# A change to a kernel

A Trainium2 kernel in raw Bass. Each change is traced through the code before it is run; then its result is given, and at the end why.

## The kernel

This version passes the check below. Parts that the changes do not touch are left out, as marked.

~~~python
from contextlib import ExitStack
import concourse.bass as bass
from concourse import mybir
F32 = mybir.dt.float32
I32 = mybir.dt.int32
ALU = mybir.AluOpType
ACT = mybir.ActivationFunctionType
AX = mybir.AxisListType
RMAX = bass.bass_isa.ReduceOp.max
P = 128
B, S, D = 64, 64, 256
TOK = B * S
CTX = 256
DH = D // P
BLK = 512
SUB = BLK // P
NBLK = TOK // BLK
LN_EPS = 1e-5
CELL_EPS = 1e-6
def rows(start, size):
    return bass.ds(start, size)
# ... lines 22 to 25 left out
    def sb(self, name, shape, dt=F32):
        return self.ctx.enter_context(self.nc.sbuf_tensor(f"{self.stage}_{name}", shape, dt))
    def ps(self, name, shape):
        return self.ctx.enter_context(self.nc.psum_tensor(f"{self.stage}_{name}", shape, F32))
    def sem(self, name):
        self.sems.append(self.nc.alloc_semaphore(f"{self.stage}_{name}"))
        return self.sems[-1]
# ... lines 33 to 52 left out
    def __init__(self, mem, const, bank_pair, name="", eps="eps"):
        self.ident, self.mhalf, self.eps = const["ident"], const["mhalf"], const[eps]
# ... lines 55 to 66 left out
        self.turned = mem.sem(name + "turned")
# ... lines 68 to 111 left out
def block_rows(x):
    return x.rearrange("(s p) d -> p s d", p=P)
def stage_masked_attention(nc, mem, const, x_in, ctx_in, mask_in, W_q, b_q, W_k, b_k, W_v, b_v, W_o, b_o, x_out):
    HEADS, DIM = 16, 16
    HALF_HEADS = P // DIM
    PAIRS = HEADS // 2
    KT = CTX // P
    UNITS = TOK // P
    STEPS = PAIRS
    PER_BATCH = STEPS // 2
    ROW, ROWS = 4, 2 * DIM
    GROUPS = 2 * DH
    SCALE = DIM ** -0.5
    SHUT = 1e20 * SCALE
    HI, LO = 0, 1
    PASSES = ((HI, HI), (HI, LO), (LO, HI))
    F32R = mybir.dt.float32r
    ident, mhalf = const["ident"], const["mhalf"]
# ... lines 130 to 152 left out
    xnT = mem.sb("xnT", [P, DH, P])
    w_kv = mem.sb("w_kv", [P, 2, 2, DH, D], F32R)
    ctxT = mem.sb("ctxT", [P, 2, DH, 2 * CTX], F32R)
    qT = mem.sb("qT", [P, 2, DH, 2, S], F32R)
# ... lines 157 to 159 left out
    prob = mem.sb("prob", [P, 2, PAIRS, CTX])
    row_min = mem.sb("row_min", [P, 2, PAIRS])
    ones = mem.sb("ones", [P, ROWS])
    probT = mem.sb("probT", [P, PER_BATCH, 2, KT, P])
    parity = mem.sb("parity", [P, 2])
    o_sb = mem.sb("o", [P, 2, DH, 2, S])
    oT = mem.sb("oT", [P, DH, P])
# ... lines 167 to 170 left out
    w_lo = mem.sem("w_lo")
# ... lines 172 to 186 left out
    q_hi = mem.sem("q_hi")
# ... lines 188 to 196 left out
    exp_done = mem.sem("exp_done")
    turn_ready = mem.sem("turn_ready")
# ... lines 199 to 201 left out
    inv_ready = mem.sem("inv_ready")
# ... lines 203 to 206 left out
    y_ready = mem.sem("y_ready")
    y_stored = [mem.sem(f"y_stored{i}") for i in range(2)]
    block = mem.block()
    W_LOADS = 8
    Q, K, V, O = range(4)
# ... lines 212 to 325 left out
    def _(pe):
# ... lines 327 to 396 left out
        def turn_probs(u, t):
            g = u * STEPS + t
            b, s = t // PER_BATCH, t % PER_BATCH
            pe.wait_ge(exp_done, g + 1)
            if t > 0 or positive(u):
                pe.wait_ge(turn_copied, g)
            for i in range(2):
                for kt in range(KT):
                    mm = pe.transpose(turn[:, (i * KT + kt) * P:(i * KT + kt + 1) * P], prob[:, b, s * 2 + i, kt * P:(kt + 1) * P], ident[:, :])
            mm.then_inc(turn_ready, 1)
        def attend(u, k, j):
# ... lines 408 to 413 left out
            for what in (VALUE, SUM):
                at = (what * DH + hf) * P
# ... lines 416 to 478 left out
    def _(act):
# ... lines 480 to 495 left out
        def copy_q(v_):
# ... lines 497 to 499 left out
            for oh in range(DH):
                ins = act.activation(qT[:, HI, oh].rearrange("p b q -> p (b q)"), ring[1][:, oh * P:(oh + 1) * P], ACT.Identity, bias=bias[:, Q, oh:oh + 1])
# ... lines 502 to 508 left out
        def exp(u, t):
            b, s = t // PER_BATCH, t % PER_BATCH
            act.wait_ge(min_found, u * STEPS + t + 1)
            for i in range(2):
                p = s * 2 + i
                ins = act.activation(prob[:, b, p, :], prob[:, b, p, :], ACT.Exp, bias=row_min[:, b, p:p + 1], scale=-1.0)
            ins.then_inc(exp_done, 1)
# ... lines 516 to 520 left out
        def store(u, k):
            act.wait_ge(y_ready, u + 1)
            act.dma_start(x_out[rows(u * P, P), :], x_res[:, k, :]).then_inc(y_stored[k], 16)
# ... lines 524 to 569 left out
        for k in range(2):
            act.wait_ge(y_stored[k], 16 * (UNITS // 2))
    @block.vector
    def _(dve):
# ... lines 574 to 581 left out
        def find_min(u, k, t):
            g = u * STEPS + t
            b, s = t // PER_BATCH, t % PER_BATCH
            if s == 0:
                if b == 0:
                    dve.wait_ge(shut_ready, u + 1)
                if positive(u):
                    dve.wait_ge(turn_ready, (u - 1) * STEPS + (b + 1) * PER_BATCH)
                dve.wait_ge(score_ready, u * 2 + b + 1)
                dve.memset(score_cell[:, :], 0.0)
            for i in range(2):
                p = s * 2 + i
                ins = dve.tensor_tensor_reduce(prob[:, b, p, :], score[p % ROW][:, p // ROW * CTX:(p // ROW + 1) * CTX],
                                               shut[:, k, b].rearrange("p t r -> p (t r)"), 1.0, 3.4e38, ALU.add, ALU.min,
                                               row_min[:, b, p:p + 1])
            ins.then_inc(min_found, 1)
        def copy_turned(u, t):
            dve.wait_ge(turn_ready, u * STEPS + t + 1)
            if t >= PER_BATCH or positive(u):
                dve.wait_ge(heads_ready, u * GROUPS + t // 2 - 1)
            dve.tensor_copy(probT[:, t % PER_BATCH].rearrange("p i k q -> p (i k q)"), turn[:, :]).then_inc(turn_copied, 1)
        def low(dst, src, hi):
            return dve.tensor_tensor(dst, src, hi.bitcast(F32), ALU.subtract)
        def low_biased(dst, src, b, hi):
            return dve.scalar_tensor_tensor(dst, src, b, hi.bitcast(F32), ALU.add, ALU.subtract)
        def q_lo(v_):
            dve.wait_ge(q_hi, v_ + 1)
            for oh in range(DH):
                lo, hi = (qT[:, part, oh].rearrange("p b q -> p (b q)") for part in (LO, HI))
                ins = low_biased(lo, ring[1][:, oh * P:(oh + 1) * P], bias[:, Q, oh:oh + 1], hi)
            ins.then_inc(q_copied, 1)
        def k_lo(v_, k, oh):
            dve.wait_ge(k_hi, v_ * DH + oh + 1)
            low_biased(kT[:, k, LO, oh, :], ring[oh][:, :], bias[:, K, oh:oh + 1], kT[:, k, HI, oh, :]).then_inc(k_copied, 1)
        def ctx_lo(v_, h):
            dve.wait_ge(ctx_hi, v_ * DH + h + 1)
            low(ctxT[:, LO, h, :], ring[h][:, :], ctxT[:, HI, h, :]).then_inc(in_copied, 1)
        def pick(u, b):
# ... lines 620 to 623 left out
            for what in (VALUE, SUM):
                ins = dve.tensor_scalar(o_sb[:, what, :, b, :], src[:, what, :, 0, :], parity[:, 0:1], None, ALU.mult)
            ins.then_inc(o_picked, 1)
            dve.wait_ge(o_picked, u * 4 + b * 2 + 1)
            for what in (VALUE, SUM):
                ins = dve.scalar_tensor_tensor(o_sb[:, what, :, b, :], src[:, what, :, 1, :], parity[:, 1:2], o_sb[:, what, :, b, :],
                                               ALU.mult, ALU.add)
            ins.then_inc(o_picked, 1)
        def invert(u):
            dve.wait_ge(o_picked, (u + 1) * 4)
            sums = o_sb[:, SUM].rearrange("p h b q -> p (h b q)")
            dve.reciprocal(sums, sums).then_inc(inv_ready, 1)
        def finish(u, k):
            dve.wait_ge(bias_added, u + 1)
            dve.wait_ge(y_mm, u + 2)
            dve.tensor_tensor(x_res[:, k, :], ring[0][:, 0:D], x_res[:, k, :], ALU.add).then_inc(y_ready, 1)
# ... lines 640 to 668 left out
        dve.tensor_reduce(parity[:, :], head_mask[:, :].rearrange("p (r o) -> p o r", o=2), AX.X, ALU.add).then_inc(prep_step, 1)
# ... lines 670 to 672 left out
        low(w_kv[:, :, LO].rearrange(merge), wT[:, K:V + 1].rearrange(merge), w_kv[:, :, HI].rearrange(merge)).then_inc(w_lo, 1)
        for h in range(DH):
            ctx_lo(0, h)
        dve.tensor_copy(oT[:, :, :], bias[:, V, :].unsqueeze(2).to_broadcast([P, DH, P])).then_inc(prep_step, 1)
        q_lo(0)
        dve.wait_ge(y_mm, 1)
        dve.tensor_tensor(out_bias[:, :], heads[:, 0:D], out_bias[:, :], ALU.add).then_inc(prep_step, 1)
# ... lines 680 to 689 left out
def stage_wide_attention(nc, mem, const, x_in, context, W_q, W_k, W_v, W_out, b_out, x_out):
    CD = context.shape[2]
    KEYS = context.shape[0] * context.shape[1]
    HEADS, DIM = W_q.shape[1] // P, P
    KB = KEYS // P
    CP, CT = CD // 2, 2
    SHARP = 1.5 * DIM ** -0.5
    HALF = BLK // 2
    UNITS = HEADS * NBLK
    POOL_BIASES = NBLK - SUB
    FIRST_QUERY, FIRST_SCORES = 2, (4, 5)
    W_LOADS = 4 * 16
    KV = 4
# ... lines 703 to 712 stand in the diff
    cT = mem.sb("cT", [CP, CT, KEYS])
    out_bias = mem.sb("out_bias", [P, D])
    w_qo = mem.sb("w_qo", [P, 2, 2 * D])
# ... lines 716 to 730 stand in the diff
    mean_var = mem.sb("mean_var", [P, NBLK * SUB, 2])
    var_eps = mem.sb("var_eps", [P, NBLK * SUB])
    neg_mean = mem.sb("neg_mean", [P, NBLK * SUB])
    rstd = mem.sb("rstd", [P, NBLK * SUB])
    shift = mem.sb("shift", [P, NBLK * SUB])
    c_loaded = mem.sem("c_loaded")
# ... lines 737 to 751 left out
    w_lo = mem.sem("w_lo")
    kv_ready = mem.sem("kv_ready")
    kv_hi = mem.sem("kv_hi")
    kv_lo = mem.sem("kv_lo")
    q_ready = mem.sem("q_ready")
    q_hi = mem.sem("q_hi")
    q_lo = mem.sem("q_lo")
    score_ready = mem.sem("score_ready")
    max_found = mem.sem("max_found")
# ... lines 761 to 770 stand in the diff
    y_ready = mem.sem("y_ready")
    y_added = mem.sem("y_added")
    y_stored = mem.sem("y_stored")
    block = mem.block()
    def walk(eng, unit):
        def head(pair, par, last):
            with eng.Fori(0, NBLK // 2 - 1) as i:
                for j in (1, 2):
                    unit(pair, par, i * 2 + j, j % 2, "mid")
            unit(pair, par, NBLK - 1, 1, "last" if last else "close")
# ... lines 781 to 783 left out
        with eng.Fori(0, HEADS // 2 - 1) as pair:
            head(pair, 0, False)
            head(pair, 1, False)
        head(HEADS // 2 - 1, 0, False)
        head(HEADS // 2 - 1, 1, True)
    def head_and_unit(pair, par, n):
        h = pair * 2 + par
        return h, h * NBLK + n
    def kv_dst(par, i, part):
        if i < 2:
            return kT[:, par, part, i * 512:(i + 1) * 512]
# ... lines 795 to 804 stand in the diff
            col = rows((pair * 2 + par) * DIM, DIM)
            for at, w in ((0, W_k), (1, W_v)):
                sp.dma_start(w_kv[:, par, at, :, :], w[:, col].rearrange("(t p) i -> p t i", p=CP)).then_inc(w_loaded[par], 16)
            sp.dma_start(w_qo[:, par, 0:D].rearrange("p (t i) -> p t i", i=DIM),
                         W_q[:, col].rearrange("(t p) i -> p t i", p=P)).then_inc(w_loaded[par], 16)
            sp.dma_start(w_qo[:, par, D:2 * D], W_out[col, :]).then_inc(w_loaded[par], 16)
        sp.dma_start(c_sb, context.rearrange("b m c -> (b m) c").rearrange("(t p) c -> p t c", p=P)).then_inc(c_loaded, 16)
# ... lines 812 to 829 stand in the diff
        def rstd_of(n):
            at = slice(n * SUB, (n + 1) * SUB)
            pool.wait_ge(var_ready, n + 1)
            pool.tensor_scalar(neg_mean[:, at], mean_var[:, at, 0], -1.0, None, ALU.mult).then_inc(var_step, 1)
            pool.tensor_tensor(var_eps[:, at], mean_var[:, at, 1], const["eps"][:, 0:SUB], ALU.add).then_inc(var_step, 1)
            pool.wait_ge(var_step, n * 3 + 2)
            pool.tensor_tensor(rstd[:, at], var_eps[:, at], const["mhalf"][:, 0:SUB], ALU.pow).then_inc(var_step, 1)
            pool.wait_ge(var_step, n * 3 + 3)
            pool.tensor_tensor(shift[:, at], neg_mean[:, at], rstd[:, at], ALU.mult).then_inc(shift_ready, 1)
        def add_bias(n):
# ... lines 840 to 860 stand in the diff
            if i < 2:
                for c in range(CT):
                    mm = pe.matmul(bank, w_kv[:, par, 0, c, :], cT[:, c, i * 512:(i + 1) * 512], start=(c == 0), stop=(c == CT - 1))
            else:
                for k in range(KB // 2):
                    kb = (i - 2) * (KB // 2) + k
                    for c in range(CT):
                        mm = pe.matmul(bank[:, k * DIM:(k + 1) * DIM], cT[:, c, kb * P:(kb + 1) * P], w_kv[:, par, 1, c, :],
                                       start=(c == 0), stop=(c == CT - 1))
            mm.then_inc(kv_ready, 1)
# ... lines 871 to 877 stand in the diff
            for half in range(KEYS // 512):
                for i, (a, b) in enumerate(PASSES):
# ... lines 880 to 903 stand in the diff
        def project_out(half, hf, par):
            pe.wait_ge(o_lo, half + 1)
            for s in range(2):
                for i, (a, b) in enumerate(PASSES):
                    mm = pe.matmul(misc_ps[:, s * D:(s + 1) * D], oT[:, hf, a, s * P:(s + 1) * P], w_qo_split[:, par, b, D:2 * D],
                                   start=(i == 0), stop=(i == 2))
            mm.then_inc(y_ready, 1)
        def unit(pair, par, n, u_par, edge):
            h, u = head_and_unit(pair, par, n)
            g = u * SUB
# ... lines 914 to 924 stand in the diff
                    if s == 2:
                        pe.wait_ge(q_lo, u + 2)
# ... lines 927 to 946 stand in the diff
                        pe.wait_ge(w_lo, h + 2)
                    query(behind, 0 if edge == "close" else n + 1)
        pe.wait_ge(c_loaded, 16)
        for c in range(CT):
            for i in range(KEYS // 512):
                for t in range(4):
                    mm = pe.transpose(score[0:CP, c, (i * 4 + t) * P:(i * 4 + t + 1) * P], c_sb[:, i * 4 + t, c * CP:(c + 1) * CP],
                                      ident[:, :])
                mm.then_inc(c_turned, 1)
        pe.wait_ge(c_copied, CT * (KEYS // 512))
        pe.wait_ge(w_loaded[0], W_LOADS)
        for i in range(KV):
            kv(0, i, first_bank(i))
        for n in range(NBLK):
            pe.wait_ge(xn_ready, n + 1)
            for t in range(DH):
                if n:
                    pe.wait_ge(xn_lo, (n - 1) * DH + t + 1)
# ... lines 965 to 983 stand in the diff
            project_out(half, hf, 1)
    @block.scalar
    def _(act):
        def weights_hi(head, par):
# ... lines 988 to 1024 stand in the diff
            act.activation(cT[:, c, at:at + 512], score[0:CP, c, at:at + 512], ACT.Copy).then_inc(c_copied, 1)
        def normalise(n):
            act.wait_ge(shift_ready, n + 1)
            if n >= 2:
                act.wait_ge(xn_turned, (n - 1) * DH)
            for s in range(SUB):
                at = n * SUB + s
                ins = act.activation(xn[:, n % 2, s, :], x_all[:, at, :], ACT.Identity, bias=shift[:, at:at + 1], scale=rstd[:, at:at + 1])
            ins.then_inc(xn_ready, 1)
# ... lines 1034 to 1051 stand in the diff
    @block.vector
    def _(dve):
        def low(dst, src, hi):
            return dve.tensor_tensor(dst, src, hi.bitcast(F32), ALU.subtract)
        def weights_lo(count, par):
            dve.wait_ge(w_hi, count)
# ... lines 1058 to 1105 stand in the diff
                        dve.wait_ge(xn_ready, NBLK)
                    x = x_all[:, (POOL_BIASES + s) * SUB:(POOL_BIASES + s + 1) * SUB, :]
                    dve.tensor_tensor(x, x, out_bias[:, :].unsqueeze(1).to_broadcast([P, SUB, D]), ALU.add).then_inc(bias_added, 1)
            if edge == "first":
                dve.wait_ge(bias_added, NBLK)
        def turned_lo(n):
            for t in range(DH):
                dve.wait_ge(xn_hi, n * DH + t + 1)
                block = slice(n * BLK, (n + 1) * BLK)
                low(xnT[:, LO, t, block], turn_ps[t][:, :], xnT[:, HI, t, block]).then_inc(xn_lo, 1)
        def stats_of(n):
            dve.wait_ge(x_loaded[n], 16)
            for s in range(n * SUB, (n + 1) * SUB):
                ins = dve.bn_stats(stats[:, s, :], x_all[:, s, :])
            ins.then_inc(stats_ready, 1)
            dve.wait_ge(stats_ready, n + 1)
# ... lines 1122 to 1146 stand in the diff
    EDGES = W_e.shape[0]
    ROW = HEADS // DH
    GROUPS = SUB * DH
    SCALE = DIM ** -0.5
    ITER = NBLK // 2
    ident = const["ident"]
    edge, source = [], []
# ... lines 1154 to 1162 left out
    HI, LO = 0, 1
    PASSES = ((HI, HI), (HI, LO), (LO, HI))
    F32R = mybir.dt.float32r
    MAT = DH * D
# ... lines 1167 to 1189 left out
    qT = mem.sb("qT", [P, DH, BLK])
    kT = mem.sb("kT", [P, DH, BLK])
    v = mem.sb("v", [P, 2, SUB, 2, P])
    prob = mem.sb("prob", [P, 2, ROW, BLK])
    row_max = mem.sb("row_max", [P, ROW, GROUPS])
    row_sum = mem.sb("row_sum", [P, ROW, GROUPS])
    inv_sum = mem.sb("inv_sum", [P, ROW, GROUPS])
    probT = mem.sb("probT", [P, ROW, BLK])
    oT = mem.sb("oT", [P, 2, DH, BLK], F32R)
# ... lines 1199 to 1232 left out
    exp_done = mem.sem("exp_done")
    summed = mem.sem("summed")
    inv_ready = mem.sem("inv_ready")
    prob_ready = mem.sem("prob_ready")
    res_ready = mem.sem("res_ready")
    z_step = mem.sem("z_step")
    y_ready = mem.sem("y_ready")
    y_stored = [mem.sem(f"y_stored{i}") for i in range(2)]
# ... lines 1241 to 1248 left out
    def raw_w(c, m):
        buf, at = (raw_places[0], m) if c % 2 == 0 else (raw_places[1 + m // 4], m % 4)
# ... lines 1251 to 1257 left out
    def half(h):
# ... lines 1259 to 1269 left out
    PROJ_ROUND = (2 * NODES - 2) * PROJ_SLOT + 2 * PROJ_LAST
# ... lines 1271 to 1291 left out
    def _(sp):
# ... lines 1293 to 1297 left out
        sp.dma_start(x_ln[:, :, :], block_rows(x_in[0:BLK, :])).then_inc(x_loaded, 16)
# ... lines 1299 to 1333 left out
    def _(pe):
# ... lines 1335 to 1339 left out
        for c in range(NODES):
            raw_here(pe, c)
            for f in range(3):
# ... lines 1343 to 1350 left out
                for oh in range(DH):
                    at = n * DH + oh
# ... lines 1353 to 1402 left out
        def scores(use, proj):
# ... lines 1404 to 1415 left out
        def turn_probs(use, a, r, X):
            pe.wait_ge(prob_ready, a * ROW + r + 1)
            dst = ring_bank(use + T_AT + r, T_AT + r)
            for s in range(SUB):
                mm = pe.transpose(dst[:, s * P:(s + 1) * P], prob[:, X, r, s * P:(s + 1) * P], ident[:, :])
            mm.then_inc(ring_ready, 1)
# ... lines 1422 to 1445 left out
        def add_output(a):
            for ih in range(DH):
                pe.wait_ge(attended_lo, a * DH + ih + 1)
                for oh in range(DH):
                    for j, (a_, b_) in enumerate(PASSES):
                        mm = pe.matmul(acc[oh][:, :], weight(a_, OUT_AT, ih, half(oh)), oT[:, b_, ih, :], start=False,
                                       stop=(ih == DH - 1 and j == 2))
                    if ih == DH - 1:
                        mm.then_inc(acc_ready, 1)
# ... lines 1455 to 1561 left out
        def exp(a, r, X):
            act.wait_ge(subtracted, a * ROW + r + 1)
            act.activation(prob[:, X, r, :], prob[:, X, r, :], ACT.Exp, scale=SCALE).then_inc(exp_done, 1)
# ... lines 1565 to 1578 left out
        def store(i, X):
            act.wait_ge(y_ready, i * 2 + X + 1)
            act.dma_start(block_rows(x_out[rows((i * 2 + X) * BLK, BLK), :]), x_res[:, X]).then_inc(y_stored[X], 16)
# ... lines 1582 to 1641 left out
    def _(dve):
# ... lines 1643 to 1648 left out
        def low(dst, src, hi, bias=None):
            if bias is None:
                return dve.tensor_tensor(dst, src, hi.bitcast(F32), ALU.subtract)
            return dve.scalar_tensor_tensor(dst, src, bias, hi.bitcast(F32), ALU.add, ALU.subtract)
# ... lines 1653 to 1731 left out
        def body(i, last):
            for c, X in slots():
# ... lines 1734 to 1764 left out
                if c in (3, 4) and X == 0 and not last:
                    Y = c - 3
# ... lines 1767 to 1771 left out
def stage_context_attention(nc, mem, const, x_in, ctx_in, x_out):
    PAIR = 2 * S
    UNITS = TOK // PAIR
    NBUF = 8
    KT = CTX // P
    ident, mhalf = const["ident"], const["mhalf"]
# ... lines 1778 to 1785 left out
    xnT = mem.sb("xnT", [P, 2, DH, P])
    ctxT = mem.sb("ctxT", [P, 2, DH, 2 * CTX])
    row_max = mem.sb("row_max", [P, 2])
    neg_max = mem.sb("neg_max", [P, 2])
    prob = mem.sb("prob", [P, 2, CTX])
    row_sum = mem.sb("row_sum", [P, 2])
    inv_sum = mem.sb("inv_sum", [P, 2])
    probT = mem.sb("probT", [P, 2, KT, P])
# ... lines 1794 to 1805 left out
    turned = mem.sem("turned")
# ... lines 1807 to 1810 left out
    max_ready = mem.sem("max_ready")
    exp_done = mem.sem("exp_done")
# ... lines 1813 to 1815 left out
    inv_ready = mem.sem("inv_ready")
    y_ready = mem.sem("y_ready")
    y_stored = [mem.sem(f"y_stored{i}") for i in range(2)]
# ... lines 1819 to 1841 left out
        def store(u, k):
            pool.wait_ge(var_ready, u + 1)
            pool.tensor_tensor(var_eps[:, k % 2, :], mean_var[:, k, 1:2], const["eps"][:, 0:1], ALU.add).then_inc(eps_added, 1)
            pool.wait_ge(eps_added, u + 1)
            pool.tensor_tensor(rstd[:, k, :], var_eps[:, k % 2, :], mhalf[:, 0:1], ALU.pow).then_inc(rstd_ready, 1)
# ... lines 1847 to 1875 left out
        def turn_probs(u, k):
            j = k % 2
            pe.wait_ge(exp_done, u + 1)
            if exists(u, k, -1):
                pe.wait_ge(probT_copied, u)
            for t in range(KT):
                mm = pe.transpose(probT_ps[:, t * P:(t + 1) * P], prob[:, j, t * P:(t + 1) * P], ident[:, :])
            mm.then_inc(probT_ready, 1)
        def attend(u, k):
            j = k % 2
            pe.wait_ge(probT_copied, u + 1)
            if exists(u, k, -1):
                pe.wait_ge(y_ready, u)
            for b in range(2):
                for t in range(KT):
                    mm = pe.matmul(out_ps[b * S:(b + 1) * S, 0:D], probT[:, j, t, b * S:(b + 1) * S],
                                   ctx_sb[:, k, b, t, :], start=(t == 0), stop=(t == KT - 1))
            mm.then_inc(out_ready, 1)
# ... lines 1894 to 1924 left out
        def exp(u, k):
            j = k % 2
            act.wait_ge(max_ready, u + 1)
            if exists(u, k, -2):
                act.wait_ge(probT_ready, u - 1)
                act.wait_ge(inv_ready, u - 1)
            act.activation(prob[:, j, :], score[j][:, 0:CTX], ACT.Exp, bias=neg_max[:, j:j + 1],
                           accum_out=row_sum[:, j:j + 1]).then_inc(exp_done, 1)
# ... lines 1933 to 1940 left out
        def store(u, k):
            act.wait_ge(y_ready, u + 1)
            act.dma_start(x_out[rows(u * PAIR, PAIR), :], y_sb[:, k % 2, :]).then_inc(y_stored[k % 2], 16)
# ... lines 1944 to 1968 left out
        def find_max(u, k):
            j = k % 2
            dve.wait_ge(score_ready, u + 1)
            dve.tensor_reduce(row_max[:, j:j + 1], score[j][:, 0:CTX], AX.X, ALU.max).then_inc(max_found, 1)
            dve.wait_ge(max_found, u + 1)
            if exists(u, k, -2):
                dve.wait_ge(exp_done, u - 1)
            dve.tensor_scalar(neg_max[:, j:j + 1], row_max[:, j:j + 1], -1.0, None, ALU.mult).then_inc(max_ready, 1)
# ... lines 1977 to 2006 left out
    ident = const["ident"]
    bank = [mem.ps(f"bank{i}", [P, 512]) for i in range(8)]
# ... lines 2009 to 2025 left out
    x_all = mem.sb("x_all", [P, NBLK * SUB, D])
    xnT = mem.sb("xnT", [P, 2, DH, BLK])
# ... lines 2028 to 2046 left out
    y_ready = mem.sem("y_ready")
    y_stored = mem.sem("y_stored")
# ... lines 2049 to 2145 left out
        def store(n):
            act.wait_ge(y_ready, (n + 1) * 2)
            act.dma_start(block_rows(x_out[rows(n * BLK, BLK), :]), of_block(n)).then_inc(y_stored, 16)
# ... lines 2149 to 2179 left out
        def stats_of(n):
            if isinstance(n, int) and n < EARLY:
                dve.wait_ge(x_loaded[n], 16)
            else:
                dve.wait_ge(rest_loaded, 16)
            norm.vector_stats(dve, n, of_block(n))
# ... lines 2186 to 2219 left out
def stage_ffn(nc, mem, const, x_in, W_fc, b_fc, A_fc, B_fc, W_proj, b_proj, A_proj, B_proj, x_out):
    F = W_fc.shape[0]
    R = A_fc.shape[0]
# ... lines 2223 to 2227 left out
    HI, LO = 0, 1
    PASSES = ((HI, HI), (HI, LO), (LO, HI))
    F32R = mybir.dt.float32r
    ident = const["ident"]
    bank = [mem.ps(f"bank{i}", [P, 512]) for i in range(8)]
# ... lines 2233 to 2245 left out
    scale = mem.sb("scale", [P, 2])
    inv_scale = mem.sb("inv_scale", [P, 2])
    x_all = mem.sb("x_all", [P, NBLK * SUB, D])
    w_split = {"fc": mem.sb("ws_fc", [P, 2, DH, F], F32R), "proj": mem.sb("ws_proj", [P, 2, FT, D], F32R)}
    xnT = mem.sb("xnT", [P, 2, DH, BLK], F32R)
# ... lines 2251 to 2266 left out
    w_lo = mem.sem("w_lo")
# ... lines 2268 to 2272 left out
    y_ready = mem.sem("y_ready")
    y_stored = mem.sem("y_stored")
# ... lines 2275 to 2303 left out
    TURNS = list(turns())
# ... lines 2305 to 2431 left out
        def store(n, j, first, last):
            act.wait_ge(y_ready, (n + 1) * 2)
            act.dma_start(block_rows(x_out[rows(n * BLK, BLK), :]), of_block(n)).then_inc(y_stored, 16)
# ... lines 2435 to 2457 left out
        def find_max(m):
            dve.wait_ge(w_loaded[NAMES[m]], 16)
            dve.tensor_reduce(amax[:, m:m + 1], flat(w[NAMES[m]]), AX.X, ALU.max, apply_absolute_value=True).then_inc(max_found, 1)
# ... lines 2461 to 2483 left out
        def low(dst, src, hi):
            return dve.tensor_tensor(dst, src, hi.bitcast(F32), ALU.subtract)
# ... lines 2486 to 2540 left out
        mem = Memory(nc, outer, "const")
        const = {"ident": mem.sb("ident", [P, P])} | {n: mem.sb(n, [P, 8]) for n in ("mhalf", "eps", "eps_cell")}
# ... lines 2543 to 2560 left out
~~~

## The check

Each version is built for the chip and then run in the instruction-level simulator with its race detector on. The run must end, and the outputs must be finite and agree with the reference within bounds. A version can fail by a data race, a semaphore race, a deadlock, NaN or inf, wrong values, a read of memory that it has not written, or a refusal by the build. The simulator fills memory that was never written with NaN and refuses most reads of bytes that still belong to an earlier tile.

## Change 1, to the kernel above

~~~diff
--- before.py
+++ after.py
@@ -703,10 +703,14 @@
     HI, LO = 0, 1
     PASSES = ((HI, HI), (HI, LO), (LO, HI))
     F32R = mybir.dt.float32r
+    F16 = mybir.dt.float16
+    LIFT = 15 * 0.6931471805599453
+    V_TOP = 2.0 ** 14
     ident = const["ident"]
     score = mem.ps("score", [P, 2, KEYS])
     turn_ps = [mem.ps(f"turn{i}", [P, 512]) for i in range(2)]
     pv_ps = mem.ps("pv", [P, 2, HALF])
+    kv_ps, query_ps = turn_ps
     misc_ps = mem.ps("misc", [P, 512])
     x_all = mem.sb("x_all", [P, NBLK * SUB, D])
     xnT = mem.sb("xnT", [P, 2, DH, TOK], F32R)
@@ -716,15 +720,22 @@
     w_qo_split = mem.sb("w_qo_split", [P, 2, 2, 2 * D], F32R)
     w_kv = mem.sb("w_kv", [CP, 2, 2, CT, DIM])
     kT = mem.sb("kT", [P, 2, 2, KEYS], F32R)
-    v = mem.sb("v", [P, 2, 2, KB, DIM], F32R)
+    v = mem.sb("v", [P, 2, 2, KB, DIM], F16)
     qT = mem.sb("qT", [P, 2, 2, BLK], F32R)
     row_max = mem.sb("row_max", [P, 2])
     neg_max = mem.sb("neg_max", [P, 2])
-    row_sum = mem.sb("row_sum", [P, 2])
-    inv_sum = mem.sb("inv_sum", [P, 2])
+    row_sum = mem.sb("row_sum", [P, 2, SUB])
+    inv_sum = mem.sb("inv_sum", [P, 2, SUB])
     prob = mem.sb("prob", [P, 2, KEYS])
-    probT = mem.sb("probT", [P, 2, 2, KB, HALF], F32R)
+    parts = mem.sb("parts", [P, 2, 2 * KEYS], F16)
+    probT = mem.sb("probT", [P, 2, 2, 2, 2 * KB, P], F16)
+    top = mem.sb("top", [P, 2])
+    all_top = mem.sb("all_top", [P, 2])
+    bound = mem.sb("bound", [P, 1])
+    v_down = mem.sb("v_down", [P, 1])
+    v_up = mem.sb("v_up", [P, 1])
     oT = mem.sb("oT", [P, 2, 2, HALF], F32R)
+    w_v_all = probT[0:CP, 0, 0].rearrange("p s k q -> p (s k q)").bitcast(F32).rearrange("p (t i) -> p t i", t=CT)
     c_sb = x_all[:, NBLK * SUB - KB:NBLK * SUB, 0:CD]
     xn = prob[:, :, :].rearrange("p x (s d) -> p x s d", d=D)
     stats = mem.sb("stats", [P, NBLK * SUB, 6])
@@ -761,10 +772,14 @@
     max_ready = mem.sem("max_ready")
     exp_done = mem.sem("exp_done")
     inv_ready = mem.sem("inv_ready")
-    prob_ready = mem.sem("prob_ready")
-    turn_ready = mem.sem("turn_ready")
-    turn_hi = mem.sem("turn_hi")
-    turn_lo = mem.sem("turn_lo")
+    part_hi = mem.sem("part_hi")
+    part_lo = mem.sem("part_lo")
+    turned = [mem.sem(f"turned{s}") for s in range(SUB)]
+    w_v_loaded = mem.sem("w_v_loaded")
+    top_set = mem.sem("top_set")
+    top_found = mem.sem("top_found")
+    top_shared = mem.sem("top_shared")
+    v_scaled = mem.sem("v_scaled")
     pv_ready = mem.sem("pv_ready")
     o_hi = mem.sem("o_hi")
     o_lo = mem.sem("o_lo")
@@ -795,10 +810,6 @@
         return v[:, par, part, (i - 2) * (KB // 2):(i - 1) * (KB // 2), :].rearrange("p k d -> p (k d)")
     def first_bank(i):
         return score[:, i // 2, i % 2 * 512:(i % 2 + 1) * 512]
-    def turned_dst(s, bank, part):
-        return probT[:, s // 2, part, bank * (KB // 2):(bank + 1) * (KB // 2), s % 2 * P:(s % 2 + 1) * P]
-    def turned_src(bank):
-        return turn_ps[bank][:, :].rearrange("p (k q) -> p k q", q=P)
     @block.sync
     def _(sp):
         def weights(pair, par):
@@ -812,18 +823,39 @@
         for n in range(NBLK):
             if (n + 1) * SUB > NBLK * SUB - KB:
                 sp.wait_ge(c_turned, CT * (KEYS // 512))
+                sp.wait_ge(top_found, 1)
             sp.dma_start(x_all[:, n * SUB:(n + 1) * SUB, :], block_rows(x_in[n * BLK:(n + 1) * BLK, :])).then_inc(x_loaded[n], 16)
             if n == 0:
                 weights(0, 0)
                 sp.dma_start(out_bias[:, :], b_out.partition_broadcast(P)).then_inc(bias_loaded, 16)
+            if n == 1:
+                sp.dma_start(w_v_all, W_v.rearrange("(t p) i -> p t i", p=CP)).then_inc(w_v_loaded, 16)
         weights(0, 1)
-        with sp.Fori(1, HEADS // 2) as pair:
-            for par in range(2):
-                sp.wait_ge(y_ready, (pair * 2 + par - 1) * (2 * NBLK))
-                weights(pair, par)
-        with sp.Fori(0, NBLK) as n:
+        def turn_probs(u, u_par, s):
+            hf = s // 2
+            sp.wait_ge(part_lo, u * SUB + s + 1)
+            if u >= 1:
+                sp.wait_ge(turned[s], u * 16)
+                sp.wait_ge(pv_ready, u * 2 - 1 + hf)
+            sp.dma_start_transpose(out=probT[:, u_par, hf, s % 2], in_=parts[:, s % 2, :]).then_inc(turned[s], 16)
+        def unit(pair, par, n, u_par, edge):
+            h, u = head_and_unit(pair, par, n)
+            for s in range(SUB):
+                turn_probs(u, u_par, s)
+            if edge == "close" and h + 2 < HEADS:
+                sp.wait_ge(w_lo, h + 1)
+                sp.wait_ge(kv_lo, (h + 1) * KV)
+                weights(pair + 1, par)
+            if h == HEADS - 1 and n >= 2:
+                store(n - 2)
+        def store(n):
             sp.wait_ge(y_added, n * 2 + ((HEADS - 1) * NBLK + 1) * 2)
-            sp.dma_start(block_rows(x_out[rows(n * BLK, BLK), :]), x_all[:, rows(n * SUB, SUB), :]).then_inc(y_stored, 16)
+            sp.dma_start(block_rows(x_out[n * BLK:(n + 1) * BLK, :]), x_all[:, n * SUB:(n + 1) * SUB, :]).then_inc(y_stored, 16)
+        for h in range(HEADS):
+            for n in range(NBLK):
+                unit(h // 2, h % 2, n, n % 2, "close" if n == NBLK - 1 and h + 1 < HEADS else "mid")
+        for n in (NBLK - 2, NBLK - 1):
+            store(n)
         sp.wait_ge(y_stored, 16 * NBLK)
     @block.gpsimd
     def _(pool):
@@ -840,21 +872,26 @@
             pool.wait_ge(xn_ready, n + 1)
             x = x_all[:, n * SUB:(n + 1) * SUB, :]
             pool.tensor_tensor(x, x, out_bias[:, :].unsqueeze(1).to_broadcast([P, SUB, D]), ALU.add).then_inc(bias_added, 1)
-        for n in range(NBLK - 1):
+        for n in range(2):
+            rstd_of(n)
+        for m in range(2):
+            pool.wait_ge(top_found, m + 1)
+            pool.partition_all_reduce(all_top[:, m:m + 1], top[:, m:m + 1], P, RMAX).then_inc(top_shared, 1)
+        for n in range(2, NBLK - 1):
             rstd_of(n)
         pool.wait_ge(bias_loaded, 16)
         add_bias(0)
         rstd_of(NBLK - 1)
         for n in range(1, POOL_BIASES):
             add_bias(n)
-        def scale_probs(g, s):
-            pool.wait_ge(inv_ready, g + 1)
-            pool.tensor_tensor(prob[:, s, :], prob[:, s, :], inv_sum[:, s:s + 1].to_broadcast([P, KEYS]), ALU.mult).then_inc(prob_ready, 1)
-        scale_probs(0, 0)
+        def take_rest(g, s):
+            pool.wait_ge(part_hi, g + 1)
+            pool.tensor_tensor(parts[:, s, KEYS:2 * KEYS], prob[:, s, :], parts[:, s, 0:KEYS], ALU.subtract).then_inc(part_lo, 1)
+        take_rest(0, 0)
         with pool.Fori(0, UNITS * SUB // 2 - 1) as i:
             for s in range(2):
-                scale_probs(i * 2 + s + 1, 1 - s)
-        scale_probs(UNITS * SUB - 1, 1)
+                take_rest(i * 2 + s + 1, 1 - s)
+        take_rest(UNITS * SUB - 1, 1)
     @block.tensor
     def _(pe):
         def kv(par, i, bank):
@@ -871,7 +908,7 @@
         def query(par, n):
             for i, (a, b) in enumerate(PASSES):
                 for t in range(DH):
-                    mm = pe.matmul(misc_ps[:, :], w_qo_split[:, par, a, t * DIM:(t + 1) * DIM], xnT[:, b, t, rows(n * BLK, BLK)],
+                    mm = pe.matmul(query_ps[:, :], w_qo_split[:, par, a, t * DIM:(t + 1) * DIM], xnT[:, b, t, rows(n * BLK, BLK)],
                                    start=(i == 0 and t == 0), stop=(i == 2 and t == DH - 1))
             mm.then_inc(q_ready, 1)
         def scores(g, par, u_par, s):
@@ -880,24 +917,16 @@
                     mm = pe.matmul(score[:, s % 2, half * 512:(half + 1) * 512], qT[:, u_par, a, s * P:(s + 1) * P],
                                    kT[:, par, b, half * 512:(half + 1) * 512], start=(i == 0), stop=(i == 2))
             mm.then_inc(score_ready, 1)
-        def turn_probs(g, s, banks_used):
-            pe.wait_ge(prob_ready, g + 1)
-            for bank in range(2):
-                if banks_used:
-                    pe.wait_ge(turn_lo, g * 2 - 1 + bank)
-                for k in range(KB // 2):
-                    at = bank * (KB // 2) + k
-                    mm = pe.transpose(turn_ps[bank][:, k * P:(k + 1) * P], prob[:, s % 2, at * P:(at + 1) * P], ident[:, :])
-                mm.then_inc(turn_ready, 1)
-        def attend(half, hf, par, part, bank_used):
+        def attend(u, u_par, hf, par, part):
             if part == 0:
-                pe.wait_ge(turn_lo, half * 4 + 4)
-                if bank_used:
-                    pe.wait_ge(o_lo, half)
+                for s in range(2):
+                    pe.wait_ge(turned[hf * 2 + s], u * 16 + 16)
+                if not isinstance(u, int) or u >= 1:
+                    pe.wait_ge(o_lo, u * 2 - 1 + hf)
             for k in range(KB // 2):
                 kb = part * (KB // 2) + k
                 for i, (a, b) in enumerate(PASSES):
-                    mm = pe.matmul(pv_ps[:, hf, :], v[:, par, a, kb, :], probT[:, hf, b, kb, :],
+                    mm = pe.matmul(pv_ps[:, hf, :], v[:, par, a, kb, :], probT[:, u_par, hf, :, b * KB + kb, :],
                                    start=(kb == 0 and i == 0), stop=(kb == KB - 1 and i == 2))
             if part == 1:
                 mm.then_inc(pv_ready, 1)
@@ -914,11 +943,8 @@
             before = 1 - par if edge == "open" else par
             behind = 1 - par if edge == "close" else par
             for s in range(SUB):
-                if edge == "close" and s >= 1:
-                    pe.wait_ge(kv_lo, (h + 1) * KV + s)
-                if edge == "open" and s == 0:
-                    pe.wait_ge(kv_lo, (h + 1) * KV)
-                turn_probs(g + s, s, edge != "first" or s >= 1)
+                if s < 2 or edge != "last":
+                    pe.wait_ge(exp_done, g + s + 1)
                 if s < 2:
                     scores(g + s + 2, par, u_par, s + 2)
                 elif edge != "last":
@@ -927,20 +953,20 @@
                         if edge == "close":
                             pe.wait_ge(kv_lo, (h + 1) * KV + 2)
                     scores(g + s + 2, behind, 1 - u_par, s - 2)
+                if s == 3:
+                    if edge == "open":
+                        pe.wait_ge(kv_lo, (h + 1) * KV)
+                    attend(u, u_par, 0, par, 0)
+                elif edge != "first":
+                    hf, part = (s + 1) // 2, (s + 1) % 2
+                    attend(u - 1, 1 - u_par, hf, before, part)
                 if edge == "close":
                     if s == 0:
                         pe.wait_ge(w_loaded[behind], (pair + par + 1) * W_LOADS)
-                    pe.wait_ge(turn_lo, (g + s) * 2 + 1)
-                    kv(behind, s, turn_ps[0][:, :])
-                if s >= 2:
-                    attend(u * 2, 0, par, s - 2, edge != "first")
-                elif edge != "first":
-                    attend(u * 2 - 1, 1, before, s, True)
+                    pe.wait_ge(kv_lo, (h + 1) * KV + s)
+                    kv(behind, s, kv_ps[:, :])
                 if edge != "first" and s >= 2:
-                    if s == 2 and edge != "last":
-                        pe.wait_ge(q_lo, u + 2)
-                    else:
-                        pe.wait_ge(y_added, u * 2 - 4 + s)
+                    pe.wait_ge(y_added, u * 2 - 4 + s)
                     project_out(u * 2 - 4 + s, s - 2, before)
                 if s == 0 and edge != "last":
                     if edge == "close":
@@ -965,19 +991,16 @@
                 for s in range(SUB):
                     mm = pe.transpose(turn_ps[t][:, s * P:(s + 1) * P], xn[:, n % 2, s, t * P:(t + 1) * P], ident[:, :])
                 mm.then_inc(xn_turned, 1)
-            if n == FIRST_QUERY:
-                pe.wait_ge(w_lo, 1)
-                query(0, 0)
-            if n in FIRST_SCORES:
-                if n == FIRST_SCORES[0]:
-                    pe.wait_ge(kv_lo, KV)
-                    pe.wait_ge(q_lo, 1)
-                s = FIRST_SCORES.index(n)
-                scores(s, 0, 0, s)
         pe.wait_ge(xn_lo, NBLK * DH)
+        pe.wait_ge(w_lo, 1)
+        query(0, 0)
+        pe.wait_ge(kv_lo, KV)
+        pe.wait_ge(q_lo, 1)
+        for s in range(2):
+            scores(s, 0, 0, s)
         walk(pe, unit)
-        for part in range(2):
-            attend(UNITS * 2 - 1, 1, 1, part, True)
+        for hf, part in ((0, 1), (1, 0), (1, 1)):
+            attend(UNITS - 1, 1, hf, 1, part)
         for hf in range(2):
             half = UNITS * 2 - 2 + hf
             pe.wait_ge(y_added, half)
@@ -988,37 +1011,50 @@
             act.activation(w_qo_split[:, par, HI, :], w_qo[:, par, :], ACT.Copy).then_inc(w_hi, 1)
         def kv_hi_part(par, i, bank, count):
             act.wait_ge(kv_ready, count)
-            act.activation(kv_dst(par, i, HI), bank, ACT.Copy).then_inc(kv_hi, 1)
+            if i < 2:
+                act.activation(kv_dst(par, i, HI), bank, ACT.Copy).then_inc(kv_hi, 1)
+            else:
+                act.activation(kv_dst(par, i, HI), bank, ACT.Copy, scale=v_down[:, :]).then_inc(kv_hi, 1)
         def query_hi(u, u_par):
             act.wait_ge(q_ready, u + 1)
-            act.activation(qT[:, u_par, HI, :], misc_ps[:, :], ACT.Copy).then_inc(q_hi, 1)
+            act.activation(qT[:, u_par, HI, :], query_ps[:, :], ACT.Copy).then_inc(q_hi, 1)
         def output_hi(half, hf):
-            act.wait_ge(pv_ready, half + 1)
-            act.activation(oT[:, hf, HI, :], pv_ps[:, hf, :], ACT.Copy).then_inc(o_hi, 1)
-        def exp(g, s):
+            act.wait_ge(pv_ready, half + 3)
+            act.activation(oT[:, hf, HI, :], pv_ps[:, hf, :], ACT.Copy, scale=v_up[:, :]).then_inc(o_hi, 1)
+        def exp(u, u_par, s):
+            g = u * SUB + s
             act.wait_ge(max_ready, g + 1)
+            if not isinstance(g, int) or g >= 2:
+                act.wait_ge(part_lo, g - 1)
             act.activation(prob[:, s % 2, :], score[:, s % 2, :], ACT.Exp, bias=neg_max[:, s % 2:s % 2 + 1], scale=SHARP,
-                           accum_out=row_sum[:, s % 2:s % 2 + 1]).then_inc(exp_done, 1)
+                           accum_out=row_sum[:, u_par, s:s + 1]).then_inc(exp_done, 1)
+        def take_leading(u, s):
+            g = u * SUB + s
+            act.wait_ge(exp_done, g + 1)
+            if s >= 2:
+                act.wait_ge(turned[s - 2], u * 16 + 16)
+            elif not isinstance(u, int) or u >= 1:
+                act.wait_ge(turned[s + 2], u * 16)
+            act.activation(parts[:, s % 2, 0:KEYS], prob[:, s % 2, :], ACT.Copy).then_inc(part_hi, 1)
         def unit(pair, par, n, u_par, edge):
             h, u = head_and_unit(pair, par, n)
             g = u * SUB
             for s in range(SUB):
-                if s + 1 < SUB or edge != "last":
-                    exp(g + s + 1, (s + 1) % 2)
+                if s + 1 < SUB:
+                    exp(u, u_par, s + 1)
+                    take_leading(u, s + 1)
+                elif edge != "last":
+                    exp(u + 1, 1 - u_par, 0)
+                    take_leading(u + 1, 0)
                 if s == 0 and edge == "close":
                     act.wait_ge(w_loaded[1 - par], (pair + par + 1) * W_LOADS)
                     weights_hi(h + 1, 1 - par)
-                if edge != "first" and s % 2 == 0:
+                if edge != "first" and s % 2 == 1:
                     output_hi(u * 2 - 2 + s // 2, s // 2)
-                for bank in range(2):
-                    act.wait_ge(turn_ready, (g + s) * 2 + bank + 1)
-                    if bank == 0 and s % 2 == 0 and edge != "first":
-                        act.wait_ge(pv_ready, u * 2 - 1 + s // 2)
-                    act.activation(turned_dst(s, bank, HI), turned_src(bank), ACT.Copy).then_inc(turn_hi, 1)
                 if s == 1 and edge != "last":
                     query_hi(u + 1, 1 - u_par)
                 if edge == "close":
-                    kv_hi_part(1 - par, s, turn_ps[0][:, :], (h + 1) * KV + s + 1)
+                    kv_hi_part(1 - par, s, kv_ps[:, :], (h + 1) * KV + s + 1)
         for i in range(CT * (KEYS // 512)):
             act.wait_ge(c_turned, i + 1)
             c, at = i // 2, i % 2 * 512
@@ -1034,18 +1070,22 @@
         act.wait_ge(w_loaded[0], W_LOADS)
         weights_hi(0, 0)
         normalise(0)
-        for i in range(KV):
+        for i in range(2):
             kv_hi_part(0, i, first_bank(i), i + 1)
         normalise(1)
         for n in range(NBLK):
+            if n == 2:
+                act.wait_ge(v_scaled, 3)
+                for i in range(2, KV):
+                    kv_hi_part(0, i, first_bank(i), i + 1)
             for t in range(DH):
                 act.wait_ge(xn_turned, n * DH + t + 1)
                 act.activation(xnT[:, HI, t, n * BLK:(n + 1) * BLK], turn_ps[t][:, :], ACT.Copy).then_inc(xn_hi, 1)
             if n + 2 < NBLK:
                 normalise(n + 2)
-            if n == FIRST_QUERY:
-                query_hi(0, 0)
-        exp(0, 0)
+        query_hi(0, 0)
+        exp(0, 0, 0)
+        take_leading(0, 0)
         walk(act, unit)
         for hf in range(2):
             output_hi(UNITS * 2 - 2 + hf, hf)
@@ -1058,48 +1098,55 @@
             low(w_qo_split[:, par, LO, :], w_qo[:, par, :], w_qo_split[:, par, HI, :]).then_inc(w_lo, 1)
         def kv_lo_part(par, i, bank, count):
             dve.wait_ge(kv_hi, count)
-            low(kv_dst(par, i, LO), bank, kv_dst(par, i, HI)).then_inc(kv_lo, 1)
+            if i < 2:
+                low(kv_dst(par, i, LO), bank, kv_dst(par, i, HI)).then_inc(kv_lo, 1)
+            else:
+                dve.scalar_tensor_tensor(kv_dst(par, i, LO), bank, v_down[:, :], kv_dst(par, i, HI), ALU.mult, ALU.subtract).then_inc(kv_lo, 1)
         def query_lo(u, u_par):
             dve.wait_ge(q_hi, u + 1)
-            low(qT[:, u_par, LO, :], misc_ps[:, :], qT[:, u_par, HI, :]).then_inc(q_lo, 1)
+            low(qT[:, u_par, LO, :], query_ps[:, :], qT[:, u_par, HI, :]).then_inc(q_lo, 1)
         def output_lo(half, hf):
             dve.wait_ge(o_hi, half + 1)
-            low(oT[:, hf, LO, :], pv_ps[:, hf, :], oT[:, hf, HI, :]).then_inc(o_lo, 1)
-        def add_output(half, hf, n):
-            x = x_all[:, rows(n * SUB + hf * 2, 2), :].rearrange("p s d -> p (s d)")
+            dve.scalar_tensor_tensor(oT[:, hf, LO, :], pv_ps[:, hf, :], v_up[:, :], oT[:, hf, HI, :].bitcast(F32), ALU.mult, ALU.subtract)\
+                .then_inc(o_lo, 1)
+        def add_output(half, hf, n, u_par):
             dve.wait_ge(y_ready, half + 1)
-            dve.tensor_tensor(x, misc_ps[:, :], x, ALU.add).then_inc(y_added, 1)
+            for s in range(hf * 2, hf * 2 + 2):
+                x = x_all[:, rows(n * SUB + s, 1), :].rearrange("p s d -> p (s d)")
+                ins = dve.scalar_tensor_tensor(x, misc_ps[:, s % 2 * D:(s % 2 + 1) * D], inv_sum[:, u_par, s:s + 1], x, ALU.mult, ALU.add)
+            ins.then_inc(y_added, 1)
         def find_max(g, s):
             one = slice(s % 2, s % 2 + 1)
             dve.wait_ge(score_ready, g + 1)
             dve.tensor_reduce(row_max[:, one], score[:, s % 2, :], AX.X, ALU.max).then_inc(max_found, 1)
             dve.wait_ge(max_found, g + 1)
-            dve.tensor_scalar(neg_max[:, one], row_max[:, one], -SHARP, None, ALU.mult).then_inc(max_ready, 1)
-        def invert_sum(g, s):
-            dve.wait_ge(exp_done, g + 1)
-            dve.reciprocal(inv_sum[:, s:s + 1], row_sum[:, s:s + 1]).then_inc(inv_ready, 1)
+            dve.tensor_scalar(neg_max[:, one], row_max[:, one], -SHARP, LIFT, ALU.mult, ALU.add).then_inc(max_ready, 1)
+        def invert_sum(u, u_par, s):
+            dve.wait_ge(exp_done, u * SUB + s + 1)
+            dve.reciprocal(inv_sum[:, u_par, s:s + 1], row_sum[:, u_par, s:s + 1]).then_inc(inv_ready, 1)
         def unit(pair, par, n, u_par, edge):
             h, u = head_and_unit(pair, par, n)
             g = u * SUB
             block_before = NBLK - 1 if edge == "open" else n - 1
             for s in range(SUB):
-                if s + 1 < SUB or edge != "last":
-                    invert_sum(g + s + 1, (s + 1) % 2)
+                if s < 2 or edge != "last":
+                    find_max(g + s + 2, s)
+                if edge != "first" and s == 3:
+                    add_output(u * 2 - 2, 0, block_before, 1 - u_par)
+                if s + 1 < SUB:
+                    invert_sum(u, u_par, s + 1)
+                elif edge != "last":
+                    invert_sum(u + 1, 1 - u_par, 0)
                 if s == 0 and edge == "close":
                     weights_lo(h + 2, 1 - par)
-                if edge != "first" and s % 2 == 0:
+                if edge != "first" and s % 2 == 1:
                     output_lo(u * 2 - 2 + s // 2, s // 2)
-                for bank in range(2):
-                    dve.wait_ge(turn_hi, (g + s) * 2 + bank + 1)
-                    low(turned_dst(s, bank, LO), turned_src(bank), turned_dst(s, bank, HI)).then_inc(turn_lo, 1)
-                    if bank == 0 and (s < 2 or edge != "last"):
-                        find_max(g + s + 2, s)
                 if s == 1 and edge != "last":
                     query_lo(u + 1, 1 - u_par)
                 if edge == "close":
-                    kv_lo_part(1 - par, s, turn_ps[0][:, :], (h + 1) * KV + s + 1)
-                if edge != "first" and s >= 2:
-                    add_output(u * 2 - 4 + s, s - 2, block_before)
+                    kv_lo_part(1 - par, s, kv_ps[:, :], (h + 1) * KV + s + 1)
+                if edge != "first" and s == 3:
+                    add_output(u * 2 - 1, 1, block_before, 1 - u_par)
                 if edge == "first":
                     if s == 0:
                         dve.wait_ge(bias_loaded, 16)
@@ -1122,25 +1169,45 @@
             for s in range(n * SUB, (n + 1) * SUB):
                 ins = dve.bn_aggr(mean_var[:, s, :], stats[:, s, :])
             ins.then_inc(var_ready, 1)
+        def find_top(m, of):
+            dve.tensor_reduce(top[0:of.shape[0], m:m + 1], of, AX.XY, ALU.max, apply_absolute_value=True).then_inc(top_found, 1)
+        def scale_values():
+            dve.wait_ge(top_shared, 2)
+            dve.tensor_tensor(bound[:, :], all_top[:, 0:1], all_top[:, 1:2], ALU.mult).then_inc(v_scaled, 1)
+            dve.wait_ge(v_scaled, 1)
+            dve.tensor_scalar(v_up[:, :], bound[:, :], CD / V_TOP, 1e-30, ALU.mult, ALU.max).then_inc(v_scaled, 1)
+            dve.wait_ge(v_scaled, 2)
+            dve.reciprocal(v_down[:, :], v_up[:, :]).then_inc(v_scaled, 1)
+        dve.memset(top[:, :], 0.0).then_inc(top_set, 1)
+        dve.memset(bound[:, :], 0.0).then_inc(pv_ready, 2)
+        dve.wait_ge(c_loaded, 16)
+        dve.wait_ge(top_set, 1)
+        find_top(0, c_sb)
         stats_of(0)
         weights_lo(1, 0)
-        for i in range(KV):
+        for i in range(2):
             kv_lo_part(0, i, first_bank(i), i + 1)
-            if i >= 1:
-                stats_of(i)
+        stats_of(1)
+        dve.wait_ge(w_v_loaded, 16)
+        find_top(1, w_v_all)
+        stats_of(2)
+        scale_values()
+        stats_of(3)
         for n in range(NBLK):
+            if n == 2:
+                for i in range(2, KV):
+                    kv_lo_part(0, i, first_bank(i), i + 1)
             turned_lo(n)
             if n + KV < NBLK:
                 stats_of(n + KV)
-            if n == FIRST_QUERY:
-                query_lo(0, 0)
-            if n in FIRST_SCORES:
-                find_max(FIRST_SCORES.index(n), FIRST_SCORES.index(n))
-        invert_sum(0, 0)
+        query_lo(0, 0)
+        for s in range(2):
+            find_max(s, s)
+        invert_sum(0, 0, 0)
         walk(dve, unit)
         for hf in range(2):
             output_lo(UNITS * 2 - 2 + hf, hf)
-            add_output(UNITS * 2 - 2 + hf, hf, NBLK - 1)
+            add_output(UNITS * 2 - 2 + hf, hf, NBLK - 1, 1)
 def stage_cell(nc, mem, const, x_in, ew, act_w, W_e, b_e, W_q, W_k, W_v, W_o, ln_g, ln_b, x_out):
     NODES, PREV, HEADS = W_q.shape[0], 5, 8
     DIM = D // HEADS
~~~

### Trace

**1. The hunks in order.**
- 703: constants `F16`, `LIFT`, `V_TOP`; `kv_ps`, `query_ps` alias `turn_ps[0]`, `turn_ps[1]`.
- 716: `v` becomes fp16; `row_sum`, `inv_sum` become `[P,2,SUB]`; new `parts`, fp16 `probT`, `top`, `all_top`, `bound`, `v_down`, `v_up`; `w_v_all` aliases `probT[0:CP,0,0]`.
- 761: `prob_ready`, `turn_*` go; `part_hi`, `part_lo`, `turned[0..3]`, `w_v_loaded`, `top_*`, `v_scaled` come.
- 795: `turned_dst`, `turned_src` removed.
- 812: SP loads `w_v_all`, DMA-transposes `parts` into `probT`, reloads weights at "close", stores in the last head.
- 840: Pool all-reduces `top`; `take_rest` writes `parts` LO.
- 871, 880, 914, 927, 965: PE query into `query_ps`, PE transposes removed, `attend` rescheduled.
- 988, 1034: ACT scaled copies, `exp`, `take_leading`.
- 1058, 1122: DVE scaled LO parts, `add_output` times `inv_sum`, `find_top`, `scale_values`, `pv_ready` seeded with 2.

Constants: SUB=4, NBLK=8. `first_bank(i)` for i=0..3 covers two 512 halves per score row, so KEYS=1024, KB=8. `g = u*4+s`.

**2. `pv_ready` with the seed.** After attend of half H (H=2u+hf) the count is H+3, matching `output_hi`'s `half + 3`. SP waits `u * 2 - 1 + hf` before rewriting `probT[:, u_par, hf]`, last read by half 2(u-2)+hf, whose count is 2u-1+hf. u=1: waits 1 and 2. The seed is one increment of 2 and is DVE's second instruction. Every attend follows it through `turned`, `part_lo`, `exp_done`, `max_ready`, so no other increment can meet that wait first.

**3. PE schedule of attend.** s=0: (u-1, hf0, part1); s=1: (u-1, hf1, part0); s=2: (u-1, hf1, part1); s=3: (u, hf0, part0). `pv_ps` is `[P,2,256]` fp32, 2 KiB, one bank if counted alone; three PSUM totals: score 4 banks, turn 2, pv 1, misc 1 = 8. So both halves share one bank. The Trainium skill, "PSUM — Partial Sum Buffer", states that two engines on one bank and quadrant collide even at disjoint columns.

**4. Does PE write hf1 while ACT or DVE reads hf0?** In unit u, `pv_ready` for half 2u-2 (hf0) fires at s=0. ACT's `output_hi(2u-2, 0)` comes at s=1 and reads `pv_ps[:,0,:]` after `pv_ready >= 2u+1`. PE at s=1 runs attend(u-1, hf1, part0) with `pe.wait_ge(o_lo, u * 2 - 1 + hf)`, where the argument is u-1: 2(u-1)-1+1 = 2u-2. `output_lo(half)` brings `o_lo` to half+1, so 2u-2 means half 2u-3 is evacuated, the previous occupant of hf1. Half 2u-2 needs 2u-1. PE's write of hf1 is therefore not held behind the reads of hf0.

The passing code waited `o_lo >= half`, that is half-1, the other half of the bank, evacuated before part 0. Here, with half = 2u'+hf, the wait is half-1: one less. The guard on the neighbour half is lost; only the same-address guard remains.

**5. Is the first case excluded otherwise?** u=1, s=1: attend(0, 0, 1, part 0); in the "mid" loop `n = i*2+j` starts at 1, u-1 may be symbolic or not; wait is `o_lo >= 0` or skipped. PE's other waits at s=1: `exp_done >= g+2`. ACT issues exp(g+2) (count g+3) at s=1 before `output_hi`; exp count g+2 comes at ACT's s=0. Also `turned[2]`, `turned[3] >= 16`, from unit 0's parts. None follows `output_hi(0,0)`. In reverse, ACT's read waits only on `pv_ready >= 3`, which fires before the hf1 matmuls. PE writes at s=1 and s=2 to hf1 and the ACT read, then the DVE read `output_lo` of hf0, are unordered in both directions. PE's first wait on `o_lo >= 1` is `project_out(0,...)` at s=2, after attend part 1.

**6. Is `pv_ps` really one bank?** 2×256×4 = 2048 bytes per partition. PSUM has 8 banks of 2 KiB and the other tensors take 7, assuming no further PSUM tensor; none is printed. All 128 partitions are written, so every quadrant is shared. The tail shows the same: attends (0,1), (1,0), (1,1) of unit UNITS-1 against `output_hi(UNITS*2-2, 0)`. Likewise s=3 attend(u, hf0, part0) waits `o_lo >= 2u-1` (half 2u-2), while ACT's s=3 `output_hi(2u-1, 1)` reads hf1 of the bank unordered.

**7. Accumulation bits in that bank.** Groups in issue order: hf0 part0 (start), hf0 part1, hf1 part0 (start), hf1 part1. No group is open when the other starts, so values are unharmed by `start`.

**8. Earlier places, prologue.** `top` memset, `top_set`, `find_top(0)`; Pool reads column 0 after `top_found >= 1`, DVE writes column 1 later, disjoint. `w_v_all` is read by `find_top(1)` long before the first transpose into `probT`, ordered through `top_shared`, `v_scaled`, `max_ready`, `part_lo`. `bound` memset versus the later write: the memset increments `pv_ready`, and DVE waits on `top_set`, which belongs to the earlier memset; no DVE wait covers it directly. This same-engine write-after-write is possible as an earlier report, also a data race. `c_sb` overwrite waits `top_found >= 1`. ACT at n=2 waits `v_scaled >= 3`; DVE reaches `scale_values` after `stats_of(2)`, Pool needs `var_ready` 2 only, so no cycle. `kv_lo_part` reads `v_down` after `kv_hi`, which follows that wait.

**9. `parts` and `prob`.** `exp` waits `part_lo >= g-1`, Pool's read of slot g-2. `take_leading` waits `turned` of g-2. Pool's LO write follows `part_hi`. SP waits `turned[s] >= u*16` before reissue, so each semaphore has one DMA in flight. `scores(g+s+2)` waits `exp_done >= g+s+1`, freeing the score slot. These close.

**10. `misc_ps`, `query_ps`, `kv_ps`.** `project_out(half)` waits `y_added >= half`. At s=3 PE needs add_output(2u-2), DVE's s=3, which follows `find_max(g+5)`; PE issues those scores at s=3 before `project_out`, so no deadlock. `kv` waits `kv_lo >= (h+1)*KV+s`. The waits ahead of `query` in `unit` are partly left out.

**11. `inv_sum` and weights.** DVE s=3 `invert_sum(u+1, 1-u_par, 0)` writes index 0 after `add_output(…,0,…,1-u_par)` read indices 0, 1 on the same engine with no wait on `y_added`; a possible later report. SP's weight reload waits `kv_lo >= (h+1)*KV`, `w_lo >= h+1`, covering head h's readers of that parity.

**12. Legality.** The Trainium skill, "DMA: Bandwidth & Descriptors", requires for a transpose a 2-byte dtype, an SBUF destination and HWDGE; fp16, `probT` and SP meet these. `w_v_all` holds 4096 fp32 per partition; the width of `W_v` is not printed. exp peaks at 2^15, within fp16.

**13. Weighing.** The shared-bank access to `pv_ps` is unordered on every schedule from unit 1, the guard lowered from `half` to `half-1`. A build refusal on the transpose shapes or space is possible but unshown. The forecast is a data race as a PSUM bank conflict.

Verdict before the run: it fails with a data race (chance of passing: 22 in 100).

### Result

The version failed with a data race.

~~~text
PsumBankConflict: PSUM bank conflict (core 0): Activation READ(wide_pv) and the earlier PE WRITE(wide_pv) both use PSUM bank 6, partitions 0-31, and nothing orders them: the earlier instruction is PE instruction #6493 and engine Activation is only synchronized with PE instructions through #6469.
Prior Instruction I-4406 :  PE Matmult out=[dt.float32@wide_pv_set+256:[[512, 128], [1, 256]]] in=[dt.float16@wide_probT_set+4480:[[16384, 128], [2048, 2], [1, 128]], dt.float16@wide_v_set+1408:[[4096, 128], [1, 128]]] start_tensor_calc=False stop_tensor_calc=False tile_size=(128, 128) tile_position=(0, 0) 
Current Instruction I-6838 : ACT Activation wait:S[wide_pv_ready]>=R[Activation_tmp_6835] out=[dt.float32r@wide_oT_set:[[1024, 128], [1, 256]]] in=[dt.float32@wide_pv_set:[[512, 128], [1, 256]], 0, dt.float32@wide_v_up_set:[[1, 128], [1, 1]], 0] func=ActivationFunctionType.Copy  update:S[wide_o_hi]++1
~~~

## Trying a fix

Steps 3 to 5 found it: in PE instruction #6493, `probT+4480` and `v+1408` decode to half 1, part 0, key block 3. It writes `pv_ps` offset 256, while Activation's `output_hi` reads offset 0, synchronized only through PE #6469. `attend` must wait for every earlier half, unit 0's second half included.

~~~diff
--- before.py
+++ after.py
@@ -922,6 +922,6 @@
                 for s in range(2):
                     pe.wait_ge(turned[hf * 2 + s], u * 16 + 16)
-                if not isinstance(u, int) or u >= 1:
-                    pe.wait_ge(o_lo, u * 2 - 1 + hf)
+                if not isinstance(u, int) or u >= 1 or hf:
+                    pe.wait_ge(o_lo, u * 2 + hf)
             for k in range(KB // 2):
                 kb = part * (KB // 2) + k
~~~

Half H = 2u+hf now starts only after `o_lo` counts H evacuations, so the Activation and Vector reads of the shared bank precede PE's next write, in the tail too. No cycle appears: at s=1 and s=3 PE issues the scores that `find_max` needs before it waits, and `output_lo` precedes `query_lo` and `kv_lo_part`. The remaining risk is step 11's overwrite of `inv_sum` without a wait, which this failure may have hidden; passing is still likelier. Chance of passing: 77 in 100.

The patched version failed with a data race.

~~~text
RaceCondition: Single-core race (core 0)
WRITE(wide_inv_sum) without proper synchronization with prior op READ(wide_inv_sum) which is DVE instruction #1893, but this WRITE is only synchronized with DVE instructions through #1891.
Prior Instruction I-8025 : DVE TensorScalarPtr out=[dt.float32@wide_x_all_set:R[DVE_tmp_8023][[8192, 128], [1, 256]]] in=[dt.float32@wide_misc_set:[[512, 128], [1, 256]], dt.float32@wide_inv_sum_set:[[8, 128], [1, 1]], dt.float32@wide_x_all_set:R[DVE_tmp_8023][[8192, 128], [1, 256]]] op0=AluOpType.mult reverse0=False op1=AluOpType.add reverse1=False apply_transpose=False is_tensor_scalar_addr=False is_scalar_tensor_tensor=True is_tensor_tensor_scan=False negate_second_output=False 
[cut]
~~~

### A second try, on top of the first

The `pv_ps` fault is gone; a second one, which step 11 suspected, now shows. DVE #1893 (I-8025) is an `add_output` instruction reading `inv_sum` as its scalar, and a later DVE write to it is ordered only through #1891. The message is cut before the writer. At s=3, `find_max` waits for its `max_found` reduction, likely #1891, and issues `tensor_scalar`, #1892. `add_output` for half 2u-2 then reads columns 0 and 1 of row 1-`u_par`, and `invert_sum(u + 1, 1 - u_par, 0)` rewrites column 0 after waiting only for `exp_done`. That counts Activation's work, which does not follow `add_output`. The repair has to supply a wait for this `add_output`: `y_added` at 2u-1. Columns 1 to 3 are rewritten after later `max_found` waits, which cover their readers.

~~~diff
--- before.py
+++ after.py
@@ -1137,4 +1137,6 @@
                     invert_sum(u, u_par, s + 1)
                 elif edge != "last":
+                    if edge != "first":
+                        dve.wait_ge(y_added, u * 2 - 1)
                     invert_sum(u + 1, 1 - u_par, 0)
                 if s == 0 and edge == "close":
~~~

`add_output` for half 2u-2 is already issued and raises `y_added` to exactly 2u-1, so the wait is always met and orders both reads before the rewrite. Unit 0 has no such reader and no wait. No cycle is added, because DVE waits for its own earlier instruction. A third hidden fault or the untested fp16 accuracy could still fail the run, but the other reuses of `parts`, `prob`, `probT` and `row_sum` trace as ordered. Chance of passing: 82 in 100.

The patched version passed the check.

The run confirms both waits together; the second was never run without the first, and the patched version was not run on a chip. The first wait cures the bank fault: PE's writes now follow every read of the shared `pv_ps` bank. The second orders the `inv_sum` rewrite for the check; that a chip would meet that fault is not shown. The writer in the second message is cut, so `invert_sum` is read from the code, and the passing run bears it out. It gives up the overlap of one half's matmuls with the other's evacuation. With all eight banks allocated, separate banks would mean sharing one with another tensor.

## Why change 1 failed

The Trainium skill, "PSUM — Partial Sum Buffer", makes a bank within a quadrant the unit to guard, so disjoint columns do not help. Before the change `pe.wait_ge(o_lo, half)` held part 0 until the neighbouring half was evacuated. On a chip the harm comes whenever the accesses overlap: status 1004 and wrong reads.

For `inv_sum` the check also wants a rewrite on one engine ordered after that engine's earlier read by a wait that covers the reader.

The trace in hindsight. Steps 4 and 5 decided the first fault: they named the reported pair before the run. Step 11 named the second, which the first failure hid; its doubt is confirmed.

Step 5 is false for the s=2 writes outside the "last" unit: `pe.wait_ge(q_lo, u + 2)` precedes them, and `query_lo` follows the `output_lo` of hf 0 on DVE, so only the s=1 writes are unordered against those reads. Step 3 announces three PSUM totals and lists four; its sum of 8 is right. Step 12 is false in "`w_v_all` holds 4096 fp32 per partition": `probT[0:CP, 0, 0]` is 2×16×128 = 4096 fp16, so 2048 fp32.

Step 10 is false in that the waits ahead of `query` are partly left out: between the listing and the diff all of the PE's `unit` is printed, and `pe.wait_ge(q_lo, u + 2)` one unit earlier covers the reads of `query_ps`.

Step 6 is false in setting attend (0, 1) of the tail against `output_hi(UNITS*2-2, 0)`: that read waits for the `pv_ready` which this attend raises, so only (1, 0) and (1, 1) are unordered against it. Step 6 also assumed no further PSUM tensor; "bank 6" for both halves settles that they share a bank. Step 13's build doubt is settled, since the version built and ran. Step 8's `bound` doubt is unfounded: `stats_of(0)` waits for `stats_ready` from a DVE instruction later than the memset and comes before `scale_values`, so that wait covers the memset too.

To carry over. When matmul groups that alternate between slices of one PSUM bank in the same quadrants are rescheduled, check that the PE's wait covers the ScalarE and VectorE reads of the other slice, not only the earlier reads of the same address. When a buffer is reused on one engine, check that a wait or an explicit drain between the last read and the rewrite covers that read.
